# Graph network layer with edge attention and radially weighted edge messages

A Trainium2 kernel in raw Bass, and a series of changes to it. Each change is traced through the code, then its result is given.

The kernel is a set of phases (`build_setup`, `build_project`, `build_attention`, `build_update`, `build_messages`, `build_output`), and in each phase every engine that the phase uses has its own program. `software_pipeline` makes most of these programs from a list of stages: in step s a stage with lag n handles tile s - n, and the stages run in listed order, first in an unrolled prologue, then in a `Fori` loop, then in a tail. Most buffers have two halves, chosen by `j` or `b`, so the data of one tile or group is replaced two tiles or groups later. Semaphores that count up per tile or per group order the engines. `after` mostly waits for the reader of a buffer's earlier contents and drops waits for a constant of zero or less.

## The inputs

The reference program's inputs, by name, type and shape:

~~~text
x: float32 [6250, 512]
src: int32 [100000]
dst: int32 [100000]
edge_attr_4: float32 [100000, 4]
edge_attr_8: float32 [100000, 8]
L0_gnn_Wk: float32 [512, 256]
L0_gnn_bk: float32 [256]
L0_gnn_Wq: float32 [512, 256]
L0_gnn_bq: float32 [256]
L0_gnn_Wv: float32 [512, 256]
L0_gnn_bv: float32 [256]
L0_gnn_Wa: float32 [256, 512]
L0_gnn_ba: float32 [512]
L0_gnn_Wf: float32 [512, 512]
L0_gnn_bf: float32 [512]
L1_gnn_W_up0: float32 [128, 128]
L1_gnn_W_up1: float32 [128, 128]
L1_gnn_W_mlp1: float32 [8, 64]
L1_gnn_W_mlp2: float32 [64, 64]
L1_gnn_W_mlp3: float32 [64, 64]
L1_gnn_W_mlp4: float32 [64, 512]
L1_gnn_W_out0: float32 [256, 128]
L1_gnn_W_out1: float32 [256, 128]
~~~

## The kernel

This version passes the check below. Parts that the changes do not touch are left out, as marked.

~~~python
from contextlib import ExitStack
import concourse.bass as bass
from concourse import mybir
ALU = mybir.AluOpType
ACT = mybir.ActivationFunctionType
AX = mybir.AxisListType
F32 = mybir.dt.float32
F32R = mybir.dt.float32r
BF16 = mybir.dt.bfloat16
I32 = mybir.dt.int32
P = 128
D = 512
H, DK = 8, 32
HD = H * DK
AW = HD + H
MUL = 128
HID = 64
RB = 8
MW = 8 * MUL
U = 4
SPAN = 32
NREP = 2
EPS = 1e-5
SILU_2MOM = 1.679177
def node_rows(n):
    full = -(-n // P) * P + P
    return -(-full // (2 * P)) * 2 * P
def edge_rows(n):
    return -(-n // (2 * U * P)) * 2 * U * P
def after(eng, sem, value):
    if not isinstance(value, int) or value > 0:
        eng.wait_ge(sem, value)
def held(eng, passed):
    eng.sem_inc(passed, 1)
def software_pipeline(eng, tiles, unroll, stages):
    rounds = tiles // unroll
    start = 1 + -(-max(lag for lag, _ in stages) // unroll)
    for t in range(start * unroll):
        for lag, stage in stages:
            if t >= lag:
                stage((t - lag) // unroll, (t - lag) % unroll)
    with eng.Fori(start, rounds) as i:
        for j in range(unroll):
            for lag, stage in stages:
                back = (j - lag) // unroll
                stage(i + back if back else i, (j - lag) % unroll)
    for t in range(rounds * unroll, tiles + max(lag for lag, _ in stages)):
        for lag, stage in stages:
            if t - lag < tiles:
                stage((t - lag) // unroll, (t - lag) % unroll)
# ... lines 51 to 56 left out
class Space:
    def __init__(self, nc, ctx, prefix):
        self.nc, self.ctx, self.prefix = nc, ctx, prefix
    def sb(self, name, shape, dt=F32):
        return self.ctx.enter_context(self.nc.sbuf_tensor(self.prefix + name, shape, dt))
    def ps(self, name, shape):
        return self.ctx.enter_context(self.nc.psum_tensor(self.prefix + name, shape, F32))
    def sem(self, name):
        return self.ctx.enter_context(self.nc.semaphore(self.prefix + name))
def build_setup(nc, w, dram, n_rows, groups):
    half_groups = groups // 2
    with ExitStack() as ctx:
# ... lines 69 to 95 left out
        N_LOADED = 3 + 3 + 4 + 2 + 2 + 2 + 4 + 4
# ... lines 97 to 124 left out
        def _(act):
            act.dma_start(w["wup"][:, 0, :], dram["L1_gnn_W_up0"]).then_inc(loaded, 16)
            act.dma_start(w["wup"][:, 1, :], dram["L1_gnn_W_up1"]).then_inc(loaded, 16)
            act.dma_start(wout[:, 0:2, :], dram["L1_gnn_W_out0"].rearrange("(c p) n -> p c n", p=P)).then_inc(loaded, 16)
            act.dma_start(wout[:, 2:4, :], dram["L1_gnn_W_out1"].rearrange("(c p) n -> p c n", p=P)).then_inc(loaded, 16)
            act.wait_ge(cleared, 3)
            for half in range(2):
                lo, hi = half * HID, (half + 1) * HID
                act.dma_start(mlp4[lo:hi, :], dram["L1_gnn_W_mlp4"]).then_inc(loaded, 16)
                act.dma_start(w["mlp1"][half * RB:(half + 1) * RB, lo:hi], dram["L1_gnn_W_mlp1"]).then_inc(loaded, 16)
                act.dma_start(w["mlp2"][lo:hi, lo:hi], dram["L1_gnn_W_mlp2"]).then_inc(loaded, 16)
                for copy in range(2):
                    act.dma_start(w["mlp3"][lo:hi, half, copy * HID:(copy + 1) * HID], dram["L1_gnn_W_mlp3"]).then_inc(loaded, 16)
            act.wait_ge(loaded, 16 * N_LOADED)
        @block.gpsimd
        def _(pool):
            pool.memset(w["mlp1"][:, :], 0.0).then_inc(cleared, 1)
            pool.memset(w["mlp2"][:, :], 0.0).then_inc(cleared, 1)
            pool.memset(w["mlp3"][:, :, :], 0.0).then_inc(cleared, 1)
            pool.memset(w["ident"][:, :], 0.0).then_inc(made, 1)
            pool.memset(w["before"][:, :], 1.0).then_inc(made, 1)
            pool.memset(w["zeros"][:, :], 0.0).then_inc(made, 1)
            pool.wait_ge(made, 3)
            pool.affine_select(out=w["ident"][:, :], in_=w["ident"][:, :], compare_op=ALU.not_equal, fill=1.0,
                               base=0, pattern=[[-1, P]], channel_multiplier=1).then_inc(made, 1)
            pool.affine_select(out=w["before"][:, :], in_=w["before"][:, :], compare_op=ALU.is_gt, fill=0.0,
                               base=0, pattern=[[-1, P]], channel_multiplier=1).then_inc(made, 1)
            pool.iota(spare_i[:, :], pattern=[[0, 1]], base=n_rows - P, channel_multiplier=1).then_inc(made, 1)
            pool.iota(iota_i[:, :], pattern=[[1, P]], base=0, channel_multiplier=0).then_inc(made, 1)
            pool.iota(part_i[:, :], pattern=[[0, 1]], base=0, channel_multiplier=1).then_inc(made, 1)
# ... lines 155 to 193 left out
def build_project(nc, w, dram, n_rows):
    tiles = n_rows // P
    with ExitStack() as ctx:
# ... lines 197 to 221 left out
        def _(sync):
            def load(i, j):
                t = 2 * i + j
                after(sync, h_ready, t - 1)
                after(sync, xh_ready, t - 1)
                sync.dma_start(x[:, j, :], dram["x"][t, :, :]).then_inc(x_in[j], 16)
            def clear(i, j):
                t = 2 * i + j
                for table in dram["att_sum_t"]:
                    sync.dma_start(table[t, :, :], w["zeros"][:, 0:AW]).then_inc(zeroed, 16)
                sync.dma_start(dram["msg_rows_t"][t, :, :], w["zeros"][:, :]).then_inc(zeroed, 16)
            def store(i, j):
                t = 2 * i + j
                after(sync, q_ready, t + 1)
                sync.dma_start(dram["q_tab_t"][t, :, :], q_out[:, j, :]).then_inc(out_q[j], 16)
                after(sync, kv_ready, t + 1)
                sync.dma_start(dram["kv_tab_t"][t, :, :], kv_out[:, j, :]).then_inc(out_kv[j], 16)
            software_pipeline(sync, tiles, 2, [(0, load), (0, clear), (3, store)])
            sync.wait_ge(zeroed, 16 * (NREP + 1) * tiles)
            for j in range(2):
                sync.wait_ge(out_q[j], 16 * tiles // 2)
                sync.wait_ge(out_kv[j], 16 * tiles // 2)
        @block.vector
        def _(dve):
            def moments(i, j):
                t = 2 * i + j
                after(dve, x_in[j], 16 * i + 16)
                dve.bn_stats(stats[:, j, :], x[:, j, :]).then_inc(stats_ready, 1)
                dve.wait_ge(stats_ready, t + 1)
                held(dve, dve_passed)
                dve.bn_aggr(mv[:, j, :], stats[:, j, :]).then_inc(mv_ready, 1)
                dve.wait_ge(std_ready, t + 1)
                after(dve, h_ready, t - 1)
                dve.reciprocal(rstd[:, j, :], std[:, j, :]).then_inc(rstd_ready, 1)
                dve.wait_ge(rstd_ready, t + 1)
                dve.scalar_tensor_tensor(out=shift[:, j, :], in0=mv[:, j, 0:1], scalar=-1.0, in1=rstd[:, j, :],
                                         op0=ALU.mult, op1=ALU.mult).then_inc(shift_ready, 1)
            def add_bias(i, j):
                t = 2 * i + j
                dve.wait_ge(multiplied, t + 1)
                after(dve, out_q[j], 16 * i)
                dve.tensor_tensor(q_out[:, j, :], ps_q[j][:, :], w["bqkv"][:, 0:HD], ALU.add).then_inc(q_ready, 1)
                after(dve, out_kv[j], 16 * i)
                dve.tensor_tensor(kv_out[:, j, :], ps_kv[j][:, :], w["bqkv"][:, HD:3 * HD],
                                  ALU.add).then_inc(kv_ready, 1)
            software_pipeline(dve, tiles, 2, [(0, moments), (2, add_bias)])
        @block.scalar
        def _(act):
            def normalise(i, j):
                t = 2 * i + j
                act.wait_ge(mv_ready, t + 1)
                after(act, rstd_ready, t - 1)
                act.activation(std[:, j, :], mv[:, j, 1:2], ACT.Sqrt, bias=w["eps"][:, :]).then_inc(std_ready, 1)
                act.wait_ge(shift_ready, t + 1)
                after(act, turned, t - 1)
                after(act, xh_ready, t - 1)
                act.activation(h[:, j, :], x[:, j, :], ACT.Relu, bias=shift[:, j, :],
                               scale=rstd[:, j, :]).then_inc(h_ready, 1)
            def copy_turned(i, j):
                t = 2 * i + j
                act.wait_ge(turned, t + 1)
                after(act, multiplied, t - 1)
                act.copy(hT[:, j, :], ps_t[j][:, :]).then_inc(hT_ready, 1)
            software_pipeline(act, tiles, 2, [(0, normalise), (0, copy_turned)])
        @block.gpsimd
        def _(pool):
            def add_residual(i, j):
                t = 2 * i + j
                pool.wait_ge(h_ready, t + 1)
                pool.tensor_tensor(w["xh"][:, t, :], x[:, j, :], h[:, j, :], ALU.add).then_inc(xh_ready, 1)
            software_pipeline(pool, tiles, 2, [(0, add_residual)])
        @block.tensor
        def _(pe):
            def turn(i, j):
                t = 2 * i + j
                pe.wait_ge(h_ready, t + 1)
                after(pe, hT_ready, t - 1)
                for c in range(D // P):
                    last = pe.transpose(ps_t[j][:, c * P:(c + 1) * P], h[:, j, c * P:(c + 1) * P], w["ident"][:, :])
                last.then_inc(turned, 1)
            def multiply(i, j):
                t = 2 * i + j
                pe.wait_ge(hT_ready, t + 1)
                after(pe, q_ready, t - 1)
                after(pe, kv_ready, t - 1)
                for c in range(D // P):
                    pe.matmul(ps_q[j][:, :], hT[:, j, c * P:(c + 1) * P], w["wqkv"][:, c, 0:HD],
                              start=(c == 0), stop=(c == D // P - 1))
                for c in range(D // P):
                    last = pe.matmul(ps_kv[j][:, :], hT[:, j, c * P:(c + 1) * P], w["wqkv"][:, c, HD:3 * HD],
                                     start=(c == 0), stop=(c == D // P - 1))
                last.then_inc(multiplied, 1)
            software_pipeline(pe, tiles, 2, [(0, turn), (1, multiply)])
def build_attention(nc, w, dram, n_edges):
    tiles = n_edges // P
    G2 = 2 * U
    with ExitStack() as ctx:
# ... lines 319 to 356 left out
        def sync_program(sync, windowed):
            def load(i, slot):
                if slot % U:
                    return
                b = slot // U
                g = 2 * i + b
                if windowed:
                    after(sync, spread, U * (g - 1))
                    held(sync, sync_passed)
                    first_node = sync.value_load(w["base"][0:1, bass.ds(g, 1)], min_val=0, max_val=w["last_base"])
                    sync.dma_start(window[:, b, :], dram["kv_tab"][bass.ds(first_node, P), :]).then_inc(window_in[b], 16)
                    after(sync, sent_by_ready, g - 1)
                    held(sync, sync_passed)
                    sync.dma_start(send_row[:, b, :],
                                   dram["dst_row"][g, :, :].to_broadcast([P, U * P])).then_inc(idx_in[b], 16)
                after(sync, gathered[b], (16 if windowed else 32) * U * i)
                held(sync, sync_passed)
                after(sync, row_f_ready, g - 1)
                held(sync, sync_passed)
                sync.dma_start(recv[:, b, :], dram["src_col"][g, :, :]).then_inc(idx_in[b], 16)
                sync.dma_start(recv_row[:, b, :, :].rearrange("p u j -> p (u j)"),
                               dram["src_row"][g, :, :].to_broadcast([P, U * P])).then_inc(idx_in[b], 16)
                if not windowed:
                    sync.dma_start(send[:, b, :], dram["dst_col"][g, :, :]).then_inc(idx_in[b], 16)
            software_pipeline(sync, tiles, G2, [(0, load)])
# ... lines 382 to 407 left out
        def vector_program(dve, windowed):
# ... lines 409 to 417 left out
            def attend(i, slot):
# ... lines 419 to 457 left out
                last.then_inc(msg_ready, 1)
            software_pipeline(dve, tiles, G2, [(0, senders), (U, attend)])
        def scalar_program(act, windowed):
            def copy_kv(i, slot):
# ... lines 462 to 468 left out
            def exponentials(i, slot):
# ... lines 470 to 473 left out
                act.wait_ge(score_ready, g + 1)
                after(act, summed, U * (g - 1))
                act.activation(m[:, b, :, HD:AW], score[:, b, :].rearrange("p (u h) -> p u h", h=H),
                               ACT.Exp, scale=float(DK) ** -0.5).then_inc(exp_ready, 1)
            def copy_sums(i, slot):
                b, u = slot // U, slot % U
                k = G2 * i + slot
                act.wait_ge(summed, k + 1)
                scatters_done(act, i - 1, slot)
                act.copy(sums[:, b, u, :], ps_sum[u][:, :]).then_inc(sums_ready, 1)
            software_pipeline(act, tiles, G2, [(0, copy_kv), (U, exponentials), (G2, copy_sums)])
        def tensor_program(pe, windowed):
            def spread_kv(i, slot):
# ... lines 487 to 496 left out
            def add_up(i, slot):
# ... lines 498 to 503 left out
                after(pe, sums_ready, k - U + 1)
                pe.matmul(ps_sum[u][:, :], same[:, b, u, :], m[:, b, u, :], start=True, stop=True).then_inc(summed, 1)
            software_pipeline(pe, tiles, G2, [(0, spread_kv), (G2, add_up)])
        @block.sync
        def _(sync):
            by_path(sync, w["wide"], sync_program)
        @block.gpsimd
        def _(pool):
            by_path(pool, w["wide"], pool_program)
        @block.vector
        def _(dve):
            by_path(dve, w["wide"], vector_program)
        @block.scalar
        def _(act):
            by_path(act, w["wide"], scalar_program)
        @block.tensor
        def _(pe):
            by_path(pe, w["wide"], tensor_program)
def build_update(nc, w, dram, n_rows):
    tiles = n_rows // P
    with ExitStack() as ctx:
# ... lines 525 to 547 left out
        part_in = [s.sem(f"part_in{j}") for j in range(2)]
        out_s = [s.sem(f"out_s{j}") for j in range(2)]
        names = ("tot_ready", "empty_ready", "den_ready", "rden_ready", "a_ready", "a_turned", "aT_ready", "multiplied1",
                 "r1T_ready", "multiplied2", "dense_ready", "x2_ready", "stats_ready", "mv_ready", "std_ready",
                 "rstd_ready", "shift_ready", "h_ready", "h_turned", "hT_ready", "multiplied3", "s_ready")
        (tot_ready, empty_ready, den_ready, rden_ready, a_ready, a_turned, aT_ready, multiplied1, r1T_ready,
         multiplied2, dense_ready, x2_ready, stats_ready, mv_ready, std_ready, rstd_ready, shift_ready, h_ready,
         h_turned, hT_ready, multiplied3, s_ready) = (s.sem(n) for n in names)
        dve_passed = s.sem("dve_passed")
        block = ctx.enter_context(nc.Block())
        @block.sync
        def _(sync):
            def load(i, j):
                t = 2 * i + j
                after(sync, tot_ready, t - 1)
                for r in range(NREP):
                    sync.dma_start(part[:, j, r, :], dram["att_sum_t"][r][t, :, :]).then_inc(part_in[j], 16)
            def store(i, j):
                t = 2 * i + j
                sync.wait_ge(s_ready, t + 1)
                sync.dma_start(dram["s_tab_t"][t, :, :], s_out[:, j, :]).then_inc(out_s[j], 16)
            software_pipeline(sync, tiles, 2, [(0, load), (8, store)])
            for j in range(2):
                sync.wait_ge(out_s[j], 16 * tiles // 2)
        @block.vector
        def _(dve):
            def normalise_sums(i, j):
                t = 2 * i + j
                dve.wait_ge(part_in[j], 16 * NREP * (i + 1))
                dve.tensor_tensor(tot[:, j, :], part[:, j, 0, :], part[:, j, 1, :], ALU.add).then_inc(tot_ready, 1)
                dve.wait_ge(tot_ready, t + 1)
                dve.tensor_scalar(empty[:, j, :], tot[:, j, HD:AW], 0.0, None, ALU.is_equal).then_inc(empty_ready, 1)
                dve.wait_ge(empty_ready, t + 1)
                dve.tensor_tensor(den[:, j, :], tot[:, j, HD:AW], empty[:, j, :], ALU.add).then_inc(den_ready, 1)
                dve.wait_ge(den_ready, t + 1)
                dve.reciprocal(rden[:, j, :], den[:, j, :]).then_inc(rden_ready, 1)
                dve.wait_ge(rden_ready, t + 1)
                after(dve, a_turned, t - 1)
                dve.scalar_tensor_tensor(out=a[:, j, :].rearrange("p (h d) -> p h d", h=H),
                                         in0=tot[:, j, 0:HD].rearrange("p (h d) -> p h d", h=H), scalar=0.0,
                                         in1=rden[:, j, :].unsqueeze(2).to_broadcast([P, H, DK]),
                                         op0=ALU.max, op1=ALU.mult).then_inc(a_ready, 1)
            def add_residual(i, j):
                t = 2 * i + j
                dve.wait_ge(multiplied2, t + 1)
                dve.tensor_tensor(dense[:, j, :], ps_2[j][:, :], w["bf"][:, :], ALU.add).then_inc(dense_ready, 1)
                dve.wait_ge(dense_ready, t + 1)
                dve.scalar_tensor_tensor(out=w["xh"][:, t, :], in0=dense[:, j, :], scalar=0.0, in1=w["xh"][:, t, :],
                                         op0=ALU.max, op1=ALU.add).then_inc(x2_ready, 1)
                dve.wait_ge(x2_ready, t + 1)
                held(dve, dve_passed)
                dve.bn_stats(stats[:, j, :], w["xh"][:, t, :]).then_inc(stats_ready, 1)
                dve.wait_ge(stats_ready, t + 1)
                held(dve, dve_passed)
                dve.bn_aggr(mv[:, j, :], stats[:, j, :]).then_inc(mv_ready, 1)
                dve.wait_ge(std_ready, t + 1)
                after(dve, h_ready, t - 1)
                dve.reciprocal(rstd[:, j, :], std[:, j, :]).then_inc(rstd_ready, 1)
                dve.wait_ge(rstd_ready, t + 1)
                dve.scalar_tensor_tensor(out=shift[:, j, :], in0=mv[:, j, 0:1], scalar=-1.0, in1=rstd[:, j, :],
                                         op0=ALU.mult, op1=ALU.mult).then_inc(shift_ready, 1)
            def copy_turned(i, j):
                t = 2 * i + j
                dve.wait_ge(h_turned, t + 1)
                after(dve, multiplied3, t - 1)
                dve.tensor_copy(hT[:, j, :], ps_h[:, :]).then_inc(hT_ready, 1)
            software_pipeline(dve, tiles, 2, [(5, copy_turned), (0, normalise_sums), (3, add_residual)])
        @block.scalar
        def _(act):
            def copy_aT(i, j):
                t = 2 * i + j
                act.wait_ge(a_turned, t + 1)
                after(act, multiplied1, t - 1)
                act.copy(aT[:, j, :, :].rearrange("p c n -> p (c n)"), ps_a[:, :]).then_inc(aT_ready, 1)
            def relu1(i, j):
                t = 2 * i + j
                act.wait_ge(multiplied1, t + 1)
                after(act, multiplied2, t - 1)
                for c in range(4):
                    act.activation(r1T[:, j, c, :], ps_1[j][:, c * P:(c + 1) * P], ACT.Relu,
                                   bias=w["ba"][:, c:c + 1]).then_inc(r1T_ready, 1)
            def norm(i, j):
                t = 2 * i + j
                act.wait_ge(mv_ready, t + 1)
                after(act, rstd_ready, t - 1)
                act.activation(std[:, j, :], mv[:, j, 1:2], ACT.Sqrt, bias=w["eps"][:, :]).then_inc(std_ready, 1)
                act.wait_ge(shift_ready, t + 1)
                after(act, h_turned, t - 1)
                act.activation(h[:, j, 0, :], w["xh"][:, t, 0:MUL], ACT.Relu, bias=shift[:, j, :],
                               scale=rstd[:, j, :]).then_inc(h_ready, 1)
                act.activation(h[:, j, 1:4, :], w["xh"][:, t, MUL:D].rearrange("p (u m) -> p m u", m=3), ACT.Relu,
                               bias=shift[:, j, :], scale=rstd[:, j, :]).then_inc(h_ready, 1)
            def copy_s(i, j):
                t = 2 * i + j
                act.wait_ge(multiplied3, t + 1)
                after(act, out_s[j], 16 * i)
                act.mul(s_out[:, j, :], ps_s[j][:, :], float(MUL) ** -0.5).then_inc(s_ready, 1)
            software_pipeline(act, tiles, 2, [(3, norm), (6, copy_s), (1, copy_aT), (2, relu1)])
        @block.tensor
        def _(pe):
            def turn_a(i, j):
                t = 2 * i + j
                pe.wait_ge(a_ready, t + 1)
                after(pe, aT_ready, t)
                for c in range(2):
                    last = pe.transpose(ps_a[:, c * P:(c + 1) * P], a[:, j, c * P:(c + 1) * P], w["ident"][:, :])
                last.then_inc(a_turned, 1)
            def layer1(i, j):
                t = 2 * i + j
                pe.wait_ge(aT_ready, t + 1)
                after(pe, r1T_ready, 4 * (t - 1))
                for o in range(4):
                    for c in range(2):
                        last = pe.matmul(ps_1[j][:, o * P:(o + 1) * P], w["wa"][:, c, o * P:(o + 1) * P], aT[:, j, c, :],
                                         start=(c == 0), stop=(c == 1))
                last.then_inc(multiplied1, 1)
            def layer2(i, j):
                t = 2 * i + j
                pe.wait_ge(r1T_ready, 4 * (t + 1))
                after(pe, dense_ready, t - 1)
                for c in range(4):
                    last = pe.matmul(ps_2[j][:, :], r1T[:, j, c, :], w["wf"][:, c, :], start=(c == 0), stop=(c == 3))
                last.then_inc(multiplied2, 1)
            def turn_h(i, j):
                t = 2 * i + j
                pe.wait_ge(h_ready, 2 * (t + 1))
                after(pe, hT_ready, t)
                for c in range(4):
                    last = pe.transpose(ps_h[:, c * P:(c + 1) * P], h[:, j, c, :], w["ident"][:, :])
                last.then_inc(h_turned, 1)
            def up(i, j):
                t = 2 * i + j
                pe.wait_ge(hT_ready, t + 1)
                after(pe, s_ready, t - 1)
                for c in range(4):
                    last = pe.matmul(ps_s[j][:, c * P:(c + 1) * P], hT[:, j, c * P:(c + 1) * P],
                                     w["wup"][:, min(c, 1), :], start=True, stop=True)
                last.then_inc(multiplied3, 1)
            software_pipeline(pe, tiles, 2, [(5, turn_h), (6, up), (3, layer2), (1, turn_a), (2, layer1)])
def build_messages(nc, w, dram, n_edges):
    tiles = n_edges // P
    G2 = 2 * U
    with ExitStack() as ctx:
        s = Space(nc, ctx, "ms_")
        send = s.sb("send", [P, 2, U], I32)
        recv = s.sb("recv", [P, 2, U], I32)
        recv_row = s.sb("recv_row", [P, 2, U, P], I32)
        y = s.sb("y", [P, 2, U, 4])
        radial = s.sb("radial", [2 * RB, 2, 2 * P])
        h1 = s.sb("h1", [P, 2 * P])
        h2 = s.sb("h2", [P, 2 * P])
        h3 = s.sb("h3", [P, 2, U * P])
        h3_parts = s.sb("h3_parts", [P, 2, U * P], F32R)
        node = s.sb("node", [P, G2, 4, MUL])
        to = s.sb("to", [P, 2, U, P])
        to_y = s.sb("to_y", [P, 2, U, 4, P])
        place = s.sb("place", [P, 2, U])
        near = s.sb("near", [P, 2, U, SPAN])
        near_y = s.sb("near_y", [P, 2, U, 4, SPAN])
        earlier = s.sb("earlier", [P, U, P])
        rank = s.sb("rank", [P, U])
        first = s.sb("first", [P, U])
        off = s.sb("off", [P, U])
        row_f = s.sb("row_f", [P, U])
        row = [s.sb(f"row{n}", [P, 1], I32) for n in range(G2)]
        dot1 = s.sb("dot1", [P, 2, MUL])
        dot2 = s.sb("dot2", [P, MUL])
        dot = s.sb("dot", [P, 2, MUL])
        prods = s.sb("prods", [P, 2, 6, MUL])
        sums = s.sb("sums", [P, 2, MW])
        ps_h = [s.ps(f"ps_h{n}", [P, U * P]) for n in range(2)]
        ps_w = [s.ps(f"ps_w{n}", [P, 4 * MUL]) for n in range(2)]
        ps_m = [s.ps(f"ps_m{n}", [P, MW]) for n in range(2)]
        idx_in = [s.sem(f"idx_in{b}") for b in range(2)]
        mlp_in = [s.sem(f"mlp_in{b}") for b in range(2)]
        gathered = [s.sem(f"gathered{n}") for n in range(G2)]
        names = ("scattered", "place_ready", "to_ready", "earlier_ready", "rank_ready", "first_ready", "off_ready",
                 "row_f_ready", "row_ready", "to_y_ready", "dot1_ready", "dot2_ready", "dot_ready", "prods_ready",
                 "hidden", "h1_ready", "h2_ready", "h3_ready", "parts_ready", "weighed", "summed",
                 "sums_ready", "pool_passed", "sync_passed")
        (scattered, place_ready, to_ready, earlier_ready, rank_ready, first_ready, off_ready,
         row_f_ready, row_ready, to_y_ready, dot1_ready, dot2_ready, dot_ready, prods_ready,
         hidden, h1_ready, h2_ready, h3_ready, parts_ready, weighed, summed,
         sums_ready, pool_passed, sync_passed) = (s.sem(n) for n in names)
        block = ctx.enter_context(nc.Block())
        def sync_program(sync, windowed):
            def load(i, slot):
                if slot % U:
                    return
                b = slot // U
                g = 2 * i + b
                after(sync, hidden, 4 * (g - 1))
                held(sync, sync_passed)
                sync.dma_start(radial[:, b, :], dram["radial"][g, :, :]).then_inc(mlp_in[b], 16)
                if windowed:
                    after(sync, place_ready, g - 1)
                else:
                    after(sync, row_f_ready, g - 1)
                held(sync, sync_passed)
                after(sync, to_y_ready, g - 1)
                held(sync, sync_passed)
                after(sync, dot_ready, U * (g - 1))
                held(sync, sync_passed)
                for u in range(U):
                    after(sync, gathered[U * b + u], 16 * i)
# ... lines 753 to 755 left out
                if not windowed:
                    sync.dma_start(recv_row[:, b, :, :].rearrange("p u j -> p (u j)"),
                                   dram["dst_row"][g, :, :].to_broadcast([P, U * P])).then_inc(idx_in[b], 16)
            software_pipeline(sync, tiles, G2, [(0, load)])
        def indices_in(eng, i, b, windowed):
            eng.wait_ge(idx_in[b], (48 if windowed else 64) * (i + 1))
        def pool_program(pool, windowed):
            def gather(i, slot):
# ... lines 764 to 767 left out
                after(pool, prods_ready, k - G2 + 1)
                held(pool, pool_passed)
                pool.indirect_dma_start(node[:, slot, :, :].rearrange("p m c -> p (m c)"), None, dram["s_tab"],
                                        bass.IndirectOffsetOnAxis(ap=send[:, b, u:u + 1], axis=0)).then_inc(gathered[slot], 16)
            def add_to_rows(i, slot):
                k = G2 * i + slot
                pool.wait_ge(sums_ready, 2 * (k + 1))
                after(pool, scattered, 16 * k)
                held(pool, pool_passed)
                pool.indirect_dma_start(dram["msg_rows"], bass.IndirectOffsetOnAxis(ap=row[slot][:, :], axis=0),
                                        sums[:, slot % 2, :], None, compute_op=ALU.add).then_inc(scattered, 16)
            def add_to_window(i, slot):
# ... lines 780 to 784 left out
                after(pool, scattered, 16 * g)
                held(pool, pool_passed)
                first_node = pool.value_load(w["base"][0:1, bass.ds(g, 1)], min_val=0, max_val=w["last_base"])
                pool.dma_start(dram["msg_cols"][:, bass.ds(first_node * 8, MW)], sums[:, b, :],
                               accum_op=ALU.add).then_inc(scattered, 16)
            if windowed:
                software_pipeline(pool, tiles, G2, [(0, gather), (G2, add_to_window)])
                pool.wait_ge(scattered, 16 * tiles // U)
            else:
                software_pipeline(pool, tiles, G2, [(0, gather), (7, add_to_rows)])
                pool.wait_ge(scattered, 16 * tiles)
        def vector_program(dve, windowed):
            def receivers(i, slot):
                if slot % U:
                    return
                b = slot // U
                g = 2 * i + b
                indices_in(dve, i, b, windowed)
                dve.tensor_tensor(place[:, b, :], recv[:, b, :], w["start"][:, bass.ds(g * U, U)],
                                  ALU.subtract).then_inc(place_ready, 1)
                dve.wait_ge(place_ready, g + 1)
                after(dve, summed, U * (g - 1))
                dve.tensor_tensor(near[:, b, :, :], w["iota_f"][:, 0:SPAN].unsqueeze(1).to_broadcast([P, U, SPAN]),
                                  place[:, b, :].unsqueeze(2).to_broadcast([P, U, SPAN]), ALU.is_equal).then_inc(to_ready, 1)
                dve.wait_ge(to_ready, g + 1)
                dve.tensor_tensor(near_y[:, b, :, :, :], near[:, b, :, :].unsqueeze(2).to_broadcast([P, U, 4, SPAN]),
                                  y[:, b, :, :].unsqueeze(3).to_broadcast([P, U, 4, SPAN]), ALU.mult).then_inc(to_y_ready, 1)
            def shared_receivers(i, slot):
                if slot % U:
                    return
                b = slot // U
                g = 2 * i + b
                indices_in(dve, i, b, windowed)
                after(dve, summed, U * (g - 1))
                dve.tensor_tensor(to[:, b, :, :], recv_row[:, b, :, :],
                                  recv[:, b, :].unsqueeze(2).to_broadcast([P, U, P]), ALU.is_equal).then_inc(to_ready, 1)
                dve.wait_ge(to_ready, g + 1)
                dve.tensor_tensor(to_y[:, b, :, :, :], to[:, b, :, :].unsqueeze(2).to_broadcast([P, U, 4, P]),
                                  y[:, b, :, :].unsqueeze(3).to_broadcast([P, U, 4, P]), ALU.mult).then_inc(to_y_ready, 1)
                dve.tensor_tensor(earlier[:, :, :], to[:, b, :, :],
                                  w["before"][:, :].unsqueeze(1).to_broadcast([P, U, P]), ALU.mult).then_inc(earlier_ready, 1)
                dve.wait_ge(earlier_ready, g + 1)
                dve.tensor_reduce(rank[:, :], earlier[:, :, :], AX.X, ALU.add).then_inc(rank_ready, 1)
# ... lines 828 to 839 left out
            def split_h3(i, slot):
# ... lines 841 to 843 left out
                g = 2 * i + b
                dve.wait_ge(h3_ready, g + 1)
                dve.tensor_tensor(h3_parts[HID:P, b, :], h3[HID:P, b, :], h3_parts[HID:P, b, :].bitcast(F32),
                                  ALU.subtract).then_inc(parts_ready, 1)
            def dots(i, slot):
                b, u, j = slot // U, slot % U, slot % 2
# ... lines 850 to 859 left out
            def products(i, slot):
                j = slot % 2
                k = G2 * i + slot
                dve.wait_ge(weighed, k + 1)
                after(dve, summed, k - 1)
                wts = ps_w[j][:, :].rearrange("p (w c) -> p w c", c=MUL)
                dve.tensor_tensor(prods[:, j, 0:5:4, :], wts[:, 0:2, :],
# ... lines 867 to 871 left out
            receivers_stage = receivers if windowed else shared_receivers
            software_pipeline(dve, tiles, G2, [(3, receivers_stage), (4, split_h3), (5, dots), (6, products)])
        def scalar_program(act, windowed):
            def silu(i, slot):
# ... lines 876 to 879 left out
                n = 3 * b + layer
                act.wait_ge(hidden, 4 * g + (layer + 1 if layer < 2 else 4))
                if layer == 0:
                    act.activation(h1[:, :], ps_h[n % 2][:, 0:2 * P], ACT.Silu, scale=float(RB) ** -0.5).then_inc(h1_ready, 1)
                elif layer == 1:
                    act.activation(h2[:, :], ps_h[n % 2][:, 0:2 * P], ACT.Silu,
                                   scale=SILU_2MOM * float(HID) ** -0.5).then_inc(h2_ready, 1)
                else:
                    after(act, weighed, U * (g - 1))
                    act.activation(h3_parts[:, b, :], ps_h[n % 2][:, :], ACT.Silu,
                                   scale=SILU_2MOM * float(HID) ** -0.5)
                    after(act, parts_ready, g - 1)
                    act.activation(h3[HID:P, b, :], ps_h[n % 2][HID:P, :], ACT.Silu,
                                   scale=SILU_2MOM * float(HID) ** -0.5).then_inc(h3_ready, 1)
            def first_dot(i, slot):
                b, u, j = slot // U, slot % U, slot % 2
# ... lines 896 to 901 left out
            def copy_group(i, slot):
# ... lines 903 to 905 left out
                g = 2 * i + b
                act.wait_ge(summed, U * (g + 1))
                after(act, scattered, 16 * (g - 1))
                for half in range(2):
                    act.copy(sums[:, b, :].rearrange("p (n k) -> p k n", k=8)[:, half * 4:(half + 1) * 4, :],
                             ps_m[b][:, half * D:(half + 1) * D].rearrange("p (k n) -> p k n", k=4)).then_inc(sums_ready, 1)
            def copy_tile(i, slot):
                k = G2 * i + slot
                act.wait_ge(summed, k + 1)
                after(act, scattered, 16 * (k - 1))
                for half in range(2):
                    act.copy(sums[:, slot % 2, half * D:(half + 1) * D],
                             ps_m[slot % 2][:, half * D:(half + 1) * D]).then_inc(sums_ready, 1)
            if windowed:
                software_pipeline(act, tiles, G2, [(0, silu), (4, first_dot), (7, copy_group)])
            else:
                software_pipeline(act, tiles, G2, [(0, silu), (4, first_dot), (7, copy_tile)])
        def tensor_program(pe, windowed):
            def mlp(i, slot):
# ... lines 925 to 928 left out
                if layer == 0:
                    pe.wait_ge(mlp_in[b], 16 * (i + 1))
                    after(pe, h2_ready, g)
                    pe.matmul(ps_h[n % 2][:, 0:2 * P], w["mlp1"][:, :], radial[:, b, :],
                              start=True, stop=True).then_inc(hidden, 1)
                elif layer == 1:
                    pe.wait_ge(h1_ready, g + 1)
                    after(pe, h3_ready, g)
                    pe.matmul(ps_h[n % 2][:, 0:2 * P], w["mlp2"][:, :], h1[:, :], start=True, stop=True).then_inc(hidden, 1)
                else:
                    pe.wait_ge(h2_ready, g + 1)
                    pe.matmul(ps_h[n % 2][:, half * 2 * P:(half + 1) * 2 * P], w["mlp3"][:, half, :], h2[:, :],
                              start=True, stop=True).then_inc(hidden, 1)
            def weigh(i, slot):
                b, u = slot // U, slot % U
                g = 2 * i + b
                k = G2 * i + slot
                if u == 0:
                    pe.wait_ge(parts_ready, g + 1)
                after(pe, prods_ready, k - 1)
                parts = h3_parts[:, b, u * P:(u + 1) * P]
                pe.matmul(ps_w[slot % 2][:, :], parts, w["mlp4_hi"][:, :], start=True, stop=False)
                pe.matmul(ps_w[slot % 2][:, :], parts, w["mlp4_lo"][:, :],
                          start=False, stop=True).then_inc(weighed, 1)
            def add_up(i, slot):
                b, u, j = slot // U, slot % U, slot % 2
                g = 2 * i + b
                k = G2 * i + slot
                if u == 0:
                    pe.wait_ge(to_y_ready, g + 1)
                pe.wait_ge(prods_ready, k + 1)
                after(pe, sums_ready, 2 * (k - 1))
# ... lines 961 to 965 left out
                pe.matmul(ps_m[j][:, 7 * MUL:8 * MUL], to[:, b, u, :], prods[:, j, 5, :],
                          start=True, stop=True).then_inc(summed, 1)
            def add_up_window(i, slot):
                b, u, j = slot // U, slot % U, slot % 2
                g = 2 * i + b
                k = G2 * i + slot
                if u == 0:
                    after(pe, sums_ready, 2 * (g - 1))
                    for half in range(2):
                        pe.matmul(ps_m[b][:, half * D:(half + 1) * D], w["zero"][:, 0:P], w["zero"][:, :],
                                  start=True, stop=False, skip_group_check=True)
                    pe.wait_ge(to_y_ready, g + 1)
                offset = pe.value_load(w["offset"][0:1, bass.ds(k, 1)], min_val=0, max_val=P - SPAN)
                pe.wait_ge(prods_ready, k + 1)
# ... lines 980 to 985 left out
                add(4, 3, 4, near_y[:, b, u, 1:4, :])
                add(7, 1, 5, near[:, b, u:u + 1, :]).then_inc(summed, 1)
            add_up_stage = add_up_window if windowed else add_up
            software_pipeline(pe, tiles, G2, [(0, mlp), (6, weigh), (7, add_up_stage)])
        @block.sync
        def _(sync):
            by_path(sync, w["wide"], sync_program)
        @block.gpsimd
        def _(pool):
            by_path(pool, w["wide"], pool_program)
        @block.vector
        def _(dve):
            by_path(dve, w["wide"], vector_program)
        @block.scalar
        def _(act):
            by_path(act, w["wide"], scalar_program)
        @block.tensor
        def _(pe):
            by_path(pe, w["wide"], tensor_program)
def build_output(nc, w, dram, n_rows):
    tiles = n_rows // P
    TERMS = [((0, 0), (7, 1)), ((4, 2), (1, 3)), ((5, 2), (2, 3)), ((6, 2), (3, 3))]
    with ExitStack() as ctx:
# ... lines 1009 to 1019 left out
        def sync_program(sync, windowed):
            def load(i, n):
                t = 4 * i + n
                if windowed:
                    after(sync, multiplied, t - 3)
                    sync.dma_start(tot[:, n, :], dram["msg_cols"][:, bass.ds(t * MW, MW)]).then_inc(tot_in[n], 16)
                else:
                    after(sync, turned, 2 * (t - 3))
                    sync.dma_start(tot[:, n, :], dram["msg_rows_t"][t, :, :]).then_inc(tot_in[n], 16)
            def store(i, n):
                t = 4 * i + n
                sync.wait_ge(out_ready, 2 * (t + 1))
                sync.dma_start(dram["out_t"][t, :, :], out[:, n % 2, :]).then_inc(stored[n % 2], 16)
            software_pipeline(sync, tiles, 4, [(0, load), (4, store)])
            for j in range(2):
                sync.wait_ge(stored[j], 16 * tiles // 2)
        def vector_program(dve, windowed):
            def add_residual(i, n):
                t = 4 * i + n
                dve.wait_ge(multiplied, t + 1)
# ... lines 1040 to 1046 left out
        def scalar_program(act, windowed):
            def copy_turned(i, n):
                t = 4 * i + n
                for half in range(2):
# ... lines 1051 to 1081 left out
        def _(sync):
            by_path(sync, w["wide"], sync_program)
        @block.vector
        def _(dve):
            by_path(dve, w["wide"], vector_program)
        @block.scalar
        def _(act):
            by_path(act, w["wide"], scalar_program)
        @block.tensor
        def _(pe):
            by_path(pe, w["wide"], tensor_program)
def build(nc, dram, n_rows, n_edges):
    groups = n_edges // (U * P)
    def scratch(name, shape, dt=F32):
        return nc.dram_tensor(name, shape, dt, kind="Internal").ap()
# ... lines 1097 to 1156 left out
WEIGHTS = ["L0_gnn_Wk", "L0_gnn_bk", "L0_gnn_Wq", "L0_gnn_bq", "L0_gnn_Wv", "L0_gnn_bv", "L0_gnn_Wa", "L0_gnn_ba",
# ... lines 1158 to 1185 left out
def kernel(**inputs):
# ... lines 1187 to 1192 left out
    for name, a in arrays.items():
        by_name[f"in_{name}"] = a
        dram[name] = nc.dram_tensor(f"in_{name}", a.shape, mybir.dt.from_np(a.dtype), kind="ExternalInput").ap()
    dram["out"] = nc.dram_tensor("out", (n_rows, D), F32, kind="ExternalOutput").ap()
# ... lines 1197 to 1200 left out
~~~

## The check

Each version is built for the chip and then run in the instruction-level simulator with its race detector on. The run must end, and the outputs must be finite and agree with the reference within bounds. A version can fail by a data race (a PSUM bank conflict among them), a semaphore race, a deadlock, NaN or inf, wrong values, a read of memory that it has not written, or a refusal by the build. The simulator fills memory that was never written with NaN and refuses most reads of bytes that still belong to an earlier tile.

## Change 1, to the kernel above

This one passes the check and is taken as given; a later change starts from it.

~~~diff
--- before.py
+++ after.py
@@ -566,7 +566,7 @@
                 t = 2 * i + j
                 sync.wait_ge(s_ready, t + 1)
                 sync.dma_start(dram["s_tab_t"][t, :, :], s_out[:, j, :]).then_inc(out_s[j], 16)
-            software_pipeline(sync, tiles, 2, [(0, load), (8, store)])
+            software_pipeline(sync, tiles, 2, [(0, load), (11, store)])
             for j in range(2):
                 sync.wait_ge(out_s[j], 16 * tiles // 2)
         @block.vector
~~~

## Change 2, on top of change 1

~~~diff
--- before.py
+++ after.py
@@ -599,9 +599,13 @@
                 dve.bn_stats(stats[:, j, :], w["xh"][:, t, :]).then_inc(stats_ready, 1)
                 dve.wait_ge(stats_ready, t + 1)
                 held(dve, dve_passed)
+                after(dve, std_ready, t - 1)
+                held(dve, dve_passed)
                 dve.bn_aggr(mv[:, j, :], stats[:, j, :]).then_inc(mv_ready, 1)
+            def scales(i, j):
+                t = 2 * i + j
                 dve.wait_ge(std_ready, t + 1)
-                after(dve, h_ready, t - 1)
+                after(dve, h_ready, 2 * (t - 1))
                 dve.reciprocal(rstd[:, j, :], std[:, j, :]).then_inc(rstd_ready, 1)
                 dve.wait_ge(rstd_ready, t + 1)
                 dve.scalar_tensor_tensor(out=shift[:, j, :], in0=mv[:, j, 0:1], scalar=-1.0, in1=rstd[:, j, :],
@@ -611,7 +615,7 @@
                 dve.wait_ge(h_turned, t + 1)
                 after(dve, multiplied3, t - 1)
                 dve.tensor_copy(hT[:, j, :], ps_h[:, :]).then_inc(hT_ready, 1)
-            software_pipeline(dve, tiles, 2, [(5, copy_turned), (0, normalise_sums), (3, add_residual)])
+            software_pipeline(dve, tiles, 2, [(8, copy_turned), (5, scales), (0, normalise_sums), (4, add_residual)])
         @block.scalar
         def _(act):
             def copy_aT(i, j):
@@ -626,11 +630,13 @@
                 for c in range(4):
                     act.activation(r1T[:, j, c, :], ps_1[j][:, c * P:(c + 1) * P], ACT.Relu,
                                    bias=w["ba"][:, c:c + 1]).then_inc(r1T_ready, 1)
-            def norm(i, j):
+            def deviation(i, j):
                 t = 2 * i + j
                 act.wait_ge(mv_ready, t + 1)
                 after(act, rstd_ready, t - 1)
                 act.activation(std[:, j, :], mv[:, j, 1:2], ACT.Sqrt, bias=w["eps"][:, :]).then_inc(std_ready, 1)
+            def normalise(i, j):
+                t = 2 * i + j
                 act.wait_ge(shift_ready, t + 1)
                 after(act, h_turned, t - 1)
                 act.activation(h[:, j, 0, :], w["xh"][:, t, 0:MUL], ACT.Relu, bias=shift[:, j, :],
@@ -642,7 +648,7 @@
                 act.wait_ge(multiplied3, t + 1)
                 after(act, out_s[j], 16 * i)
                 act.mul(s_out[:, j, :], ps_s[j][:, :], float(MUL) ** -0.5).then_inc(s_ready, 1)
-            software_pipeline(act, tiles, 2, [(3, norm), (6, copy_s), (1, copy_aT), (2, relu1)])
+            software_pipeline(act, tiles, 2, [(5, deviation), (1, copy_aT), (2, relu1), (10, copy_s), (6, normalise)])
         @block.tensor
         def _(pe):
             def turn_a(i, j):
@@ -683,7 +689,7 @@
                     last = pe.matmul(ps_s[j][:, c * P:(c + 1) * P], hT[:, j, c * P:(c + 1) * P],
                                      w["wup"][:, min(c, 1), :], start=True, stop=True)
                 last.then_inc(multiplied3, 1)
-            software_pipeline(pe, tiles, 2, [(5, turn_h), (6, up), (3, layer2), (1, turn_a), (2, layer1)])
+            software_pipeline(pe, tiles, 2, [(1, turn_a), (2, layer1), (3, layer2), (9, up), (7, turn_h)])
 def build_messages(nc, w, dram, n_edges):
     tiles = n_edges // P
     G2 = 2 * U
~~~

The change splits norm into deviation and normalise, moves the reciprocal and shift into scales, adjusts waits, and gives the vector, scalar and tensor queues of build_update new lags and orders. Two things are to be checked: whether deviation and scales have finished reading mv[:, j, :] before bn_aggr rewrites it, and whether every wait is signalled by work that no queue places behind that wait.

`bn_aggr` of tile t rewrites `mv[:, j, :]`, last filled for tile t - 2. `deviation` reads column 1 and adds one to `std_ready` per tile, so `after(dve, std_ready, t - 1)` covers tile t - 2. `scales` reads column 0 for tile t - 2 in vector step t + 3, ahead of `add_residual` of tile t in step t + 4. The Trainium skill's PSUM page calls this queue strict FIFO, and `bn_aggr` also waits for a `bn_stats` queued behind that read. `scales` rewrites `rstd` and `shift` behind `after(dve, h_ready, 2 * (t - 1))`, which covers both activations of `normalise` for tile t - 2, and `deviation` rewrites `std` behind `after(act, rstd_ready, t - 1)`.

Five waits on another queue name work of the same step s: `normalise_sums` on `load`, `scales` on `deviation`, `copy_aT` on `turn_a`, `relu1` on `layer1`, `turn_h` on `copy_turned`. The signalling stages head their queue's step, except `layer1`, which follows only `turn_a`; all five wait on earlier steps alone.

Every other wait on another queue names an earlier step: `copy_s` of tile s - 10 needs `up` and `store` of step s - 1, and `store` of tile s - 11 needs `copy_s` of step s - 1. The longest new prologue, 12 steps, lies within the 14 that `(11, store)` already runs.

Verdict: it passes the check.

Result: the version passed the check.

## Change 3, on top of change 2

~~~diff
--- before.py
+++ after.py
@@ -566,7 +566,7 @@
                 t = 2 * i + j
                 sync.wait_ge(s_ready, t + 1)
                 sync.dma_start(dram["s_tab_t"][t, :, :], s_out[:, j, :]).then_inc(out_s[j], 16)
-            software_pipeline(sync, tiles, 2, [(0, load), (11, store)])
+            software_pipeline(sync, tiles, 2, [(0, load), (8, store)])
             for j in range(2):
                 sync.wait_ge(out_s[j], 16 * tiles // 2)
         @block.vector
~~~

The change lowers the lag of store in the sync program of build_update from 11 tiles to 8, with the other queues' lags kept. Two things are to be checked: whether copy_s can signal s_ready for a tile without needing a load that sync issues after that tile's store, and whether up can signal multiplied3 for that tile from only the tiles already loaded.

With `(8, store)` the sync queue issues `load` for tiles 0 to 8 and then `store` of tile 0, which waits for `s_ready` 1. `copy_s` gives that in scalar step 10, behind `deviation` of tile 5, which waits for `mv_ready` 6. The sixth signal comes from `add_residual` of tile 5 in vector step 9, where `normalise_sums` of tile 9 stands before it. That stage waits on `part_in[1]` for 16 * NREP * 5 = 160, while tiles 1, 3, 5 and 7 give 4 * 32 = 128. So `copy_s` of tile 0 needs `load` of tile 9.

`up` of tile 0 runs in tensor step 9, behind `turn_a` of tile 8, `layer1` of tile 7 and `layer2` of tile 6. These need loads up to tile 8 only, and `copy_turned` of tile 0 signals `hT_ready` in vector step 8. `multiplied3` is signalled.

`load` of tile 9 stands behind `store` of tile 0. Sync waits for scalar, scalar for vector, and vector for that load, with `s_ready` at 0 and `mv_ready` at 5.

Verdict: it deadlocks.

Result: the version deadlocked.

~~~text
DeadlockException: Deadlock detected!
simulate(): machine quiescent with 9 timeline(s) still parked — deadlock:
  Core 0: DVE waits for SP, SP waits for ACT, ACT waits for DVE.
  The program has branches, so an instruction said to be still to come may never run.
  Core 0: DVE is stuck at I-3177 (TensorTensor, kernel.py:577): up_part_in1 (Sem164) is 128 and must be >= 160. SP I-2923 (DMACopy, kernel.py:564) would add 16, but comes 1 instruction after I-2921, where SP is stuck; 3 more instructions would add to it.
  Core 0: SP is stuck at I-2921 (DMACopy, kernel.py:568): up_s_ready (Sem188) is 0 and must be >= 1. ACT I-3532 (Activation, kernel.py:650) would add 1, but comes 9 instructions after I-3520, where ACT is stuck; 13 more instructions would add to it.
[cut]
~~~

## Change 4, to the kernel above

~~~diff
--- before.py
+++ after.py
@@ -683,7 +683,7 @@
                     last = pe.matmul(ps_s[j][:, c * P:(c + 1) * P], hT[:, j, c * P:(c + 1) * P],
                                      w["wup"][:, min(c, 1), :], start=True, stop=True)
                 last.then_inc(multiplied3, 1)
-            software_pipeline(pe, tiles, 2, [(5, turn_h), (6, up), (3, layer2), (1, turn_a), (2, layer1)])
+            software_pipeline(pe, tiles, 2, [(1, turn_a), (2, layer1), (3, layer2), (9, up), (7, turn_h)])
 def build_messages(nc, w, dram, n_edges):
     tiles = n_edges // P
     G2 = 2 * U
~~~

The change reorders the tensor queue's stages in build_update and raises the lags of turn_h from 5 to 7 and up from 6 to 9. Two things are to be checked: whether copy_s can receive multiplied3 without up standing behind work that needs a later copy_aT, and whether copy_turned can receive h_turned without turn_h standing behind a turn_a that needs a later normalise_sums.

`copy_s` of tile 0 comes in scalar step 6, before `copy_aT` of tile 5, and waits for `multiplied3` 1. `up`, with lag 9, gives that in tensor step 9. Ahead of it, in step 7, `turn_a` of tile 6 waits for `aT_ready` 6, which is `copy_aT` of tile 5. These two queues would block each other there.

`copy_turned` of tile 0 opens vector step 5 and waits for `h_turned` 1, which `turn_h`, with lag 7, gives in tensor step 7. `turn_a` of tile 5 opens tensor step 6 and waits for `a_ready` 6. Vector steps 0 to 4 ran `normalise_sums` for five tiles, so `a_ready` is 5. The sixth signal belongs to `normalise_sums` of tile 5, listed after `copy_turned` in vector step 5.

The vector engine waits for the tensor engine with `h_turned` at 0, and the tensor engine waits for the vector engine. This circle closes first: `add_residual` of tile 2 stands behind the same `copy_turned`, so the scalar engine stops at `norm` in step 5, short of `copy_s`.

Verdict: it deadlocks.

Result: the version deadlocked.

~~~text
DeadlockException: Deadlock detected!
simulate(): machine quiescent with 10 timeline(s) still parked — deadlock:
  Core 0: DVE waits for PE, PE waits for DVE.
  The program has branches, so an instruction said to be still to come may never run.
  Core 0: DVE is stuck at I-3076 (TensorCopy, kernel.py:613): up_h_turned (Sem185) is 0 and must be >= 1. PE I-3699 (Matmult, kernel.py:676) would add 1, but comes 37 instructions after I-3656, where PE is stuck; 13 more instructions would add to it.
  Core 0: PE is stuck at I-3656 (EventSemaphore, just before kernel.py:653): up_a_ready (Sem171) is 5 and must be >= 6. DVE I-3087 (TensorScalarPtr, kernel.py:586) would add 1, but comes 6 instructions after I-3076, where DVE is stuck; 4 more instructions would add to it.
[cut]
~~~
